# A change to a kernel

A Trainium2 kernel in raw Bass. Each change is traced through the code before it is run; then its result is given, and at the end why.

## The inputs

From the reference program:

~~~python
kernel_name = 'mk_gnn_resnorm_d2_gnn_r8_28f723'
~~~

The reference program's inputs, by name, type and shape:

~~~text
x: float32 [6250, 128]
src: int32 [100000]
dst: int32 [100000]
edge_weight: float32 [100000]
L0_gnn_W1: float32 [128, 128]
L0_gnn_b1: float32 [128]
L0_gnn_W2: float32 [256, 128]
L0_gnn_b2: float32 [128]
L0_gnn_W3: float32 [128, 128]
L0_gnn_b3: float32 [128]
L1_gnn_W: float32 [128, 128]
L1_gnn_b: float32 [128]
~~~

## The kernel

This version passes the check below. Parts that the changes do not touch are left out, as marked.

~~~python
import concourse.bass as bass
from concourse import mybir
from contextlib import ExitStack
P = 128
D = 128
N = 6250
E = 100000
H = -(-N // P)
NP = P * H
HX = -(-H // 4) * 4
GT = 4
GE = GT * P
TA = 2 * GT
PA = 98
T = PA * TA
EP = T * P
G = T // GT
# ... lines 18 to 25 stand in the diff
LASTE = E - (PA - 1) * EPA
CH = 7
CN = CH * P
NORM = [8, 8, 8, 8, 8, 6, 3]
NC = len(NORM)
XL = 16
NBK = H
SL = 3
CK = 2
FR = P
K = T // CK
GK = GT // CK
# ... lines 38 to 40 left out
NF = K
NPAIR = NF + NBK - 1
PU = 20
PL = 10
# ... lines 45 to 55 stand in the diff
THIRD = 1.0 / 3.0
NB = -(-H // GT)
LO = 64
# ... lines 59 to 66 stand in the diff
F32 = mybir.dt.float32
I32 = mybir.dt.int32
U8 = mybir.dt.uint8
BF = mybir.dt.bfloat16
def gnn_kernel(nc, x, src, dst, edge_weight, W1, b1, W2, b2, W3, b3, WL, bL, out):
    ds = bass.ds
    IOA = bass.IndirectOffsetOnAxis
    with ExitStack() as ctx:
        def sb(name, shape, dt=F32):
            return ctx.enter_context(nc.sbuf_tensor(name, shape, dt))
        def psum(name, shape):
            return ctx.enter_context(nc.psum_tensor(name, shape, F32))
        def sem(name):
            return ctx.enter_context(nc.semaphore(name))
        def dram(name, shape, dt=F32):
            return nc.dram_tensor(name, shape, dt, kind="Internal").ap()
        q_tab = dram("q_tab", [NP, D])
        seg_tab = dram("seg_tab", [EP, D])
        p_tab = dram("p_tab", [HX * P, D])
# ... lines 86 to 88 left out
        seg_row_tab = dram("seg_row_tab", [G, 2, GE], U8)
# ... lines 90 to 92 left out
        after = sb("after", [P, P])
# ... lines 94 to 98 left out
        iota_p = sb("iota_p", [P, 1])
        iota_f = sb("iota_f", [P, P])
        node_id = sb("node_id", [P, H])
        diff = sb("diff", [P, P])
# ... lines 103 to 111 stand in the diff
        is_last = sb("is_last", [P, 1])
# ... lines 113 to 130 left out
        qg = whole[:, 3 * HX * D:3 * HX * D + RING * GE].rearrange("p (r t d) -> p r t d", t=GT, d=D)
# ... lines 132 to 146 left out
        blk_t = sb("blk_t", [P, T])
        src_ti = sb("src_ti", [P, T], I32)
        late = sb("late", [P, 2, T])
        w_t, slot_t = late[:, 0, :], late[:, 1, :]
# ... lines 151 to 167 left out
        part = sb("part", [P, max(NORM), 6])
        mv = sb("mv", [P, H, 2])
        std = sb("std", [P, H])
# ... lines 171 to 185 stand in the diff
        begin = sb("begin", [NBK, 1])
# ... lines 187 to 193 left out
        slot_cols = slot_vals[:, :, :].rearrange("p k v -> p (k v)")
        run = sb("run", [P, 2, GE])
        run_e = sb("run_e", [P, UN, GT, D])
        l1 = lambda at, n: whole[:, at:at + n]
        loaded = l1(2 * GT * 132, PL * RW).rearrange("p (r w) -> p r w", w=RW)
        pick = l1(HX * D, 2 * CK * GK * SLOTS).rearrange("p (s j e) -> p s j e", s=2, j=CK)
        fat = l1(HX * D + 2 * GT * SLOTS, RR * RW).rearrange("p (r w) -> p r w", w=RW)
        node_hot = l1(HX * D, PS * SL * P).rearrange("p (r q n) -> p r q n", q=SL, n=P)
        later = junk[0:WIDE, :, :].rearrange("p t d -> p (t d)").bitcast(BF)[:, 0:2 * GK * FR].rearrange("p (s c j) -> p s c j", s=2, c=GK)
# ... lines 203 to 215 stand in the diff
        rel_rows = m1[:, :, :].rearrange("p a e -> p (a e)").bitcast(U8)
# ... lines 217 to 224 left out
        hot = [c for a in (win[:, :, :, :].rearrange("p a t d -> p (a t d)"), oh[:, :, :].rearrange("p a e -> p (a e)"),
# ... lines 226 to 228 left out
        m1_ps = psum("m1_ps", [P, 2, GE])
        z_ps = psum("z_ps", [P, 2, GE])
        t_ps = psum("t_ps", [P, 2, GE])
        s_ps = psum("s_ps", [P, 2, GE])
# ... lines 233 to 239 left out
        COUNT, MANY = GT * NBK, GT * NBK + GK * NBK
        firsts_bank, step_bank = s_ps[0:WIDE, 0, 0:K], s_ps[0:WIDE, 0, 0:K]
        begin_bank, passed_bank = s_ps[0:NBK, 1, 0:1], t_ps[:, 0, 0:NPAIR]
        fat_bank = [z_ps, t_ps]
# ... lines 244 to 250 stand in the diff
        pads_set = sem("pads_set")
        dst_ld, src_ld, w_ld, wt_ld = map(sem, ("dst_ld", "src_ld", "w_ld", "wt_ld"))
        x_ld = [sem(f"x_ld{k}") for k in range(-(-H // XL))]
        consts_a, consts = sem("consts_a"), sem("consts")
        dve_own, counted = sem("dve_own"), sem("counted")
# ... lines 256 to 259 left out
        src_ready, tr_out, tr_copied = sem("src_ready"), sem("tr_out"), sem("tr_copied")
# ... lines 261 to 264 left out
        tile_rows = [sem(f"tile_rows{k}") for k in range(len(edge_rows))]
# ... lines 266 to 276 stand in the diff
        turn_done, passed_ps, pairs_done, blocks_done = map(sem, ("turn_done", "passed_ps", "pairs_done", "blocks_done"))
        fat_zero = sem("fat_zero")
        q_ld = [sem(f"q_ld{s}") for s in range(RING)]
        oh_done, m1_done, relu1, z_done, relu2, run_done, t_done, run_ev = map(
            sem, ("oh_done", "m1_done", "relu1", "z_done", "relu2", "run_done", "t_done", "run_ev"))
# ... lines 282 to 286 left out
        rel_ready, perm_step, perm_ready, vals_ps, vals_in = map(sem, ("rel_ready", "perm_step", "perm_ready", "vals_ps", "vals_in"))
# ... lines 288 to 291 left out
        fat_st = [sem(f"fat_st{s}") for s in range(RR)]
# ... lines 293 to 295 left out
        def grp(i, r, n=UN):
# ... lines 297 to 311 stand in the diff
        node = lambda a: a.rearrange("(h p) d -> p h d", p=P)
        block = ctx.enter_context(nc.Block())
        @block.gpsimd
        def _(pool):
            nc.gpsimd.memset(ident[:], 0.0).then_inc(consts_a, 1)
            nc.gpsimd.memset(shift[:], 0.0).then_inc(consts_a, 1)
# ... lines 318 to 324 stand in the diff
            nc.gpsimd.iota(lasts[:, TA:TA + 1], pattern=[[0, 1]], base=0, channel_multiplier=TA, **kw).then_inc(consts, 1)
# ... lines 326 to 338 stand in the diff
                                    pattern=[[1, P]], channel_multiplier=-1).then_inc(consts, 1)
            nc.gpsimd.affine_select(out=shift[:], in_=shift[:], compare_op=ALU.not_equal, fill=1.0, base=-1,
                                    pattern=[[-1, P]], channel_multiplier=1).then_inc(consts, 1)
            nc.gpsimd.affine_select(out=corner[:], in_=corner[:], compare_op=ALU.not_equal, fill=1.0, base=1 - P,
                                    pattern=[[1, P]], channel_multiplier=P).then_inc(consts, 1)
            pool.wait_ge(consts, CONSTS - 1)
            nc.gpsimd.affine_select(out=diff[:], in_=ident[:], compare_op=ALU.not_equal, fill=-1.0, base=-1,
                                    pattern=[[1, P]], channel_multiplier=-1).then_inc(consts, 1)
# ... lines 347 to 350 left out
            for c in range(CH):
                k = c % len(edge_rows)
                pool.wait_ge(tile_found, c + 1)
                if c >= len(edge_rows):
                    pool.wait_ge(counted, c - len(edge_rows) + 1)
                for h in range(CH):
# ... lines 357 to 372 stand in the diff
            pool.wait_ge(fat_zero, 1)
            for k in range(K):
# ... lines 375 to 378 left out
                pool.indirect_dma_start(tab[:, :], IOA(ap=row_at[0:FR, k:k + 1], axis=0), fat[0:FR, k % RR, :], None).then_inc(fat_st[k % RR], 16)
        @block.sync
        def _(sp):
# ... lines 382 to 398 left out
            for a, sbuf in ((seg_row_tab[:, 0, :], rel_u8), (seg_row_tab[:, 1, :], cont_u8)):
                sp.dma_start(a.rearrange("(p q) e -> p q e", p=PA),
                             sbuf[:, :].rearrange("p (q e) -> p q e", e=GE)).then_inc(tabs_st, 16)
            sp.wait_ge(base_ld, 16)
            sp.dma_start(base_row[:, :], base_tab[:, :]).then_inc(base_ld, 16)
            for k in range(HX // GT):
                sp.wait_ge(pq_sb, 2 * k + 2)
# ... lines 406 to 414 stand in the diff
            bases = {}
            def windows(table, g):
                if g % 2 == 0:
                    _, bases[0] = nc.values_load_multi_w_load_instructions(
                        base_row[0:1, GT * g:GT * (g + 2)], engines=bass.OrderedEngineSet([mybir.EngineType.SP]), min_val=0, max_val=NP,
# ... lines 420 to 444 stand in the diff
                         rel_rows[:, 0:full_rows * P].rearrange("p (j e) -> p j e", e=P)).then_inc(rel_st, 16)
            sp.dma_start(rel_tab[full_rows * P:SL * K, :], rel_rows[0:SL * K - full_rows * P, full_rows * P:(full_rows + 1) * P]).then_inc(rel_st, 16)
# ... lines 447 to 486 left out
        def _(act):
# ... lines 488 to 543 left out
            def relu_2(i, r):
                s = r % 2
                act.wait_ge(z_done, grp(i, r) + 1)
                nc.scalar.activation(z_ps[:, s, :], z_ps[:, s, :], ACT.Relu, bias=bias[:, 2:3]).then_inc(relu2, 1)
            def run_copy(i, r):
                act.wait_ge(t_done, grp(i, r) + 1)
                if old(i, r - UN):
                    act.wait_ge(run_st[r % UN], 16 * i_of(i, r))
                nc.scalar.activation(run_e[:, r % UN, :, :], t_ps[:, r % 2, :].rearrange("p (t d) -> p t d", d=D), ACT.Copy).then_inc(run_ev, 1)
            def store(i, r):
# ... lines 554 to 573 stand in the diff
                nc.scalar.activation(std[:, cols], mv[:, cols, 1], ACT.Sqrt, bias=eps[:]).then_inc(std_done, 1)
# ... lines 575 to 632 left out
        def _(dve):
# ... lines 634 to 738 left out
            places(0, 0, SPLIT * CH, (SPLIT + 1) * CH)
            one_hots(range(SPLIT * CH))
            for c in range(SPLIT + 1, CH):
# ... lines 742 to 779 stand in the diff
                    dve.wait_ge(p_ps, HX // GT)
                    link(V.tensor_scalar(src_hi[:], src_ti[:, 0:T], 8, None, ALU.logical_shift_right))
                    V.tensor_scalar(vals[:, :, 0], rel_t[:], float(RELS), None, ALU.mult)
                if part == 1:
                    V.tensor_scalar(vals[:, :, 1], src_hi[:], 256.0, None, ALU.mult)
                    link(V.scalar_tensor_tensor(vals[:, :, 2], src_hi[:], -256.0, src_ti[:, 0:T], ALU.mult, ALU.add))
                if part == 2:
                    link(V.tensor_copy(w_hi, w_t[:]))
                    link(V.tensor_tensor(w_rest[:], w_t[:], w_hi, ALU.subtract))
# ... lines 789 to 828 stand in the diff
                if old(i, r - 2, RING):
                    dve.wait_ge(t_done, grp(i, r - 2, RING) + 1)
                first = 0.0
# ... lines 832 to 863 stand in the diff
# ... lines 864 to 866 left out
# ... lines 867 to 881 stand in the diff
                link(last)
                for h in range(NORM[c]):
                    last = V.bn_aggr(mv[:, norm_cols[c].start + h, :], part[:, h, :])
                last.then_inc(var_done, 1)
            def scales(n, c):
# ... lines 887 to 889 left out
# ... lines 890 to 896 stand in the diff
# ... lines 897 to 901 left out
            V.tensor_tensor_scan(total[:], lots[:], lots[:], 0.0, ALU.add, ALU.max).then_inc(sums_done, 1)
# ... lines 903 to 907 left out
            V.tensor_scalar(moved[:], moved[:], begin[:, :], None, ALU.add).then_inc(moved_done, 1)
            link(V.tensor_scalar(last_f[:], total[:, K - 1:K], begin[:, :], -1.0, ALU.add, ALU.add))
            link(V.tensor_scalar(last_i[:], last_f[:], 0.0, None, ALU.max))
            link(V.tensor_scalar(last_i[:], last_i[:], 7, None, ALU.logical_shift_right))
# ... lines 912 to 918 stand in the diff
            dve.wait_ge(rel_split, 1)
            V.scalar_tensor_tensor(slot_vals[:, :, 0], rel_f[:], -float(RELS), slot_vals[:, :, 0], ALU.mult, ALU.add).then_inc(rel_split, 1)
# ... lines 921 to 924 left out
            V.tensor_tensor(step_b[LO:WIDE, :], step_bank[LO:WIDE], step_hi[LO:WIDE], ALU.subtract).then_inc(step_done, 1)
# ... lines 926 to 1032 left out
        def _(pe):
# ... lines 1034 to 1118 left out
            for b in range(HX // GT):
                if b >= len(place_ps):
                    pe.wait_ge(p_ev, b - len(place_ps) + 1)
                for j in range(GT):
# ... lines 1123 to 1179 stand in the diff
            pe.wait_ge(tr_copied, 3)
            def second(i, r):
                s = r % 2
                pe.wait_ge(relu1, grp(i, r, RING) + 1)
                if old(i, r - 2, RING):
                    pe.wait_ge(run_done, grp(i, r - 2, RING) + 1)
                mm(z_ps[:, s, :], lhsT=w3[:], rhs=m1[:, s, :], start=True, stop=True).then_inc(z_done, 1)
            def by_edge(i, r):
                s = r % 2
                pe.wait_ge(run_done, grp(i, r, RING) + 1)
                if old(i, r - 2, RING):
                    pe.wait_ge(run_ev, grp(i, r - 2, RING) + 1)
                for j in range(GT):
# ... lines 1193 to 1209 stand in the diff
            mm(begin_bank, lhsT=after[0:NBK, 0:NBK], rhs=total[:, K - 1:K], start=True, stop=True).then_inc(begin_ps, 1)
            pe.wait_ge(moved_done, 1)
            mm(step_bank, lhsT=diff_w[:], rhs=moved[:], start=True, stop=True).then_inc(step_ps, 1)
            pe.wait_ge(turn_done, 1)
            pe.wait_ge(run_ev, G)
            mm(passed_bank, lhsT=ones[0:NBK, :], rhs=passed[:], start=True, stop=True).then_inc(passed_ps, 1)
# ... lines 1216 to 1295 left out
~~~

## The check

Each version is built for the chip and then run in the instruction-level simulator with its race detector on. The run must end, and the outputs must be finite and agree with the reference within bounds. A version can fail by a data race, a semaphore race, a deadlock, NaN or inf, wrong values, a read of memory that it has not written, or a refusal by the build. The simulator fills memory that was never written with NaN and refuses most reads of bytes that still belong to an earlier tile.

## Change 1, to the kernel above

~~~diff
--- before.py
+++ after.py
@@ -18,8 +18,8 @@
 UN = 4
 IT = G // UN
 RING = 3 * UN
-RB = 6
-LATE = 2
+RB = 3 * UN
+AHEAD = 3
 ITR = G // RING
 EPA = TA * P
 LASTN = N - (H - 1) * P
@@ -45,11 +45,9 @@
 PS = 5
 AHEAD = 4
 RR = 8
-SLOT_STEPS = 3
-SB = 4
-ST = SB * GT
+SLOT_STEPS = 5
+ST = 2 * GT
 NV = 6
-PERM_LAG = 6
 PERM_STEPS = 4
 RELS = 8192
 ROUND = 12582912.0
@@ -59,8 +57,8 @@
 WIDE = LO + NBK
 SPLIT = 4
 EPS = 1e-5
-WEIGHTS, CONSTS = 6, 14
-assert sum(NORM) == H and SPLIT * CH % GT == 0 and H == CH * CH and G % UN == 0 and NPAIR % PU == 0 and CK * P + (SL - 1) * NBK <= SL * FR and RR % (2 * GK) == 0 and G % SB == 0 and RING % SB == 0 and N < RELS and 0 < LASTE <= EPA and 0 < LASTN <= P
+WEIGHTS, CONSTS = 6, 13
+assert sum(NORM) == H and SPLIT * CH % GT == 0 and H == CH * CH and G % UN == 0 and NPAIR % PU == 0 and CK * P + (SL - 1) * NBK <= SL * FR and RR % (2 * GK) == 0 and G % 2 == 0 and RING % UN == 0 and UN % 2 == 0 and N < RELS and 0 < LASTE <= EPA and 0 < LASTN <= P
 ALU = mybir.AluOpType
 ACT = mybir.ActivationFunctionType
 AX_X = mybir.AxisListType.X
@@ -103,9 +101,8 @@
         scratch = sb("scratch", [P, NPAIR])
         after_b = sb("after_b", [P, P], BF)
         ones_b = sb("ones_b", [P, P], BF)
-        three_b = sb("three_b", [P, P], BF)
         unit_b = sb("unit_b", [P, GK * NBK], BF)
-        keep = sb("keep", [P, GK, NBK + 1])
+        keep = sb("keep", [P, 2 * GK, NBK + 1])
         after_w = sb("after_w", [NBK, WIDE])
         diff_w = sb("diff_w", [NBK, WIDE])
         step_b = sb("step_b", [WIDE, K], BF)
@@ -171,15 +168,15 @@
         rstd = sb("rstd", [P, H])
         shift_by = sb("shift_by", [P, H])
         eps = sb("eps", [P, 1])
-        row_bc = sb("row_bc", [P, RB, 2 * GE], U8)
+        row_bc = sb("row_bc", [P, UN, 2 * GE], U8)
         win = sb("win", [P, UN, GT, D])
         oh = sb("oh", [P, 2, GE])
         junk = sb("junk", [P, GT, P])
-        blk_oh = sb("blk_oh", [P, 2, GT, NBK], BF)
-        third = sb("third", [P, GK * NBK])
-        rows3 = sb("rows3", [P, GK, NBK + 1])
-        first_b = sb("first_b", [P, 2, GK, NBK + 1], BF)
-        _, picked = (scratch[:, k * GT * NBK:(k + 1) * GT * NBK].rearrange("p (t b) -> p t b", b=NBK) for k in range(2))
+        blk_oh = sb("blk_oh", [P, 4, GT, NBK], BF)
+        third = sb("third", [P, 2, GK * NBK])
+        rows3 = sb("rows3", [P, 2 * GK, NBK + 1])
+        first = sb("first", [P, 2 * GK, NBK + 1])
+        picked = scratch[:, 0:2 * GT * NBK].rearrange("p (t b) -> p t b", b=NBK)
         many = whole[0:NBK, 4 * HX * D:4 * HX * D + K]
         firsts, step_hi = (whole[0:WIDE, 4 * HX * D + k * K:4 * HX * D + (k + 1) * K] for k in (1, 2))
         lots, total, moved, passed = (whole[0:NBK, 3 * HX * D + k * NPAIR:3 * HX * D + k * NPAIR + (K, K, K, NPAIR)[k]] for k in range(4))
@@ -203,13 +200,15 @@
         row_at = sb("row_at", [P, K], I32)
         free0 = 2 * HX * D
         vals = l1(free0, T * NV // 2).bitcast(BF).rearrange("p (t v) -> p t v", v=NV)
-        row_hot = l1(free0 + T * NV // 2, ST * P // 2).bitcast(BF).rearrange("p (t r) -> p t r", r=P)
-        slot_hot = l1(free0 + T * NV // 2 + ST * P // 2, ST * SL * NV // 2).bitcast(BF).rearrange("p (t q v) -> p t q v", q=SL, v=NV)
-        free1 = free0 + T * NV // 2 + ST * P // 2 + ST * SL * NV // 2
+        row_hot = l1(free0 + T * NV // 2, ST * P).bitcast(BF).rearrange("p (s t r) -> p s t r", s=2, r=P)
+        slot_hot = l1(free0 + T * NV // 2 + ST * P, ST * SL * NV).bitcast(BF).rearrange("p (s t q v) -> p s t q v", s=2, q=SL, v=NV)
+        free1 = free0 + T * NV // 2 + ST * P + ST * SL * NV
         src_hi = l1(free1, T).bitcast(I32)
         w_rest = l1(free1 + T, T)
         slot_third, slot_row, slot_q = (l1(free1 + 2 * T + k * ST, ST) for k in range(3))
         q_hot = l1(free1 + 2 * T + 3 * ST, ST * SL).rearrange("p (t q) -> p t q", q=SL)
+        edge_oh = l1(HX * D, 4 * GE).rearrange("p (r e) -> p r e", e=GE)
+        edge_row = l1(HX * D + 4 * GE, RB * GE // 2).bitcast(U8).rearrange("p (r e) -> p r e", e=2 * GE)
         after_l1 = 3 * HX * D + 4 * NPAIR
         comb_i, rel_i = (l1(after_l1 + k * SL * K, SL * K).bitcast(I32) for k in range(2))
         rel_f = l1(after_l1 + 2 * SL * K, SL * K)
@@ -244,7 +243,7 @@
         sum_bank = [a[:, k, 0:D] for a in (m1_ps, z_ps, t_ps) for k in range(2)][:PS]
         VALS = MANY + GK
         VG = GK * SL * NV
-        vals_of = lambda s: s_ps[:, s, VALS:VALS + SB // 2 * VG]
+        vals_bank = s_ps[:, :, VALS:VALS + VG]
         rel_banks = [z_ps[:, 0, :], z_ps[:, 1, :], m1_ps[:, 0, :]]
         lasts_v = lambda c: s_ps[:, c % 2, 0:CH * (TA + 1)].rearrange("p (h k) -> p h k", k=TA + 1)
         end_ps, in_col_ps, col_full_ps = s_ps[:, 1, 0:H], s_ps[:, 0, 0:H], s_ps[:, 0, H:2 * H]
@@ -266,11 +265,10 @@
         start_done, start_next = sem("start_done"), sem("start_next")
         full_done, full_sum = sem("full_done"), sem("full_sum")
         places_done, hot_done, placed_ps, placed = map(sem, ("places_done", "hot_done", "placed_ps", "placed"))
-        row_ld = [sem(f"row_ld{s}") for s in range(RB)]
+        row_ld = [sem(f"row_ld{s}") for s in range(RB // 2)]
         win_ld = [sem(f"win_ld{s}") for s in range(UN)]
         p_ps, p_ev, p_st = map(sem, ("p_ps", "p_ev", "p_st"))
         blk_done, slot_ps, slot_step, slot_done, many_ev = map(sem, ("blk_done", "slot_ps", "slot_step", "slot_done", "many_ev"))
-        first_done, occ_ps = sem("first_done"), sem("occ_ps")
         xw_st = sem("xw_st")
         lots_done, firsts_ps, sums_done, begin_ps, moved_done, step_ps, step_done = map(
             sem, ("lots_done", "firsts_ps", "sums_done", "begin_ps", "moved_done", "step_ps", "step_done"))
@@ -297,15 +295,15 @@
             return n * i + r
         def i_of(i, r, n=UN):
             return n // UN * i + r // UN
+        def pair(i, w, n=RING):
+            return n // 2 * i + w
         def runs(i, r, n=UN):
             return not isinstance(i, int) or 0 <= n * i + r < G
         def old(i, r, n=UN):
             return not isinstance(i, int) or n * i + r >= 0
-        def turn_of(i, r):
-            return RING // SB * i + r // SB
-        ROWS0 = [len(range(r, G, RB)) for r in range(RB)]
+        ROWS0 = [len(range(r, G // 2, RB // 2)) for r in range(RB // 2)]
         WINS0 = [len(range(r, G, UN)) for r in range(UN)]
-        PAIRS0 = [16 * (ROWS0[r] + (IT if r < UN else 0)) for r in range(RB)] + [16 * GT * (WINS0[r] + IT) for r in range(UN)]
+        PAIRS0 = [16 * (ROWS0[r] + (IT if r < UN else 0)) for r in range(RB // 2)] + [16 * GT * (WINS0[r] + IT) for r in range(UN)]
         def batch(b):
             return range(b * GT, min(H, (b + 1) * GT))
         tiles = tab.rearrange("(f p) w -> f p w", p=P)
@@ -318,7 +316,6 @@
             nc.gpsimd.memset(corner[:], 0.0).then_inc(consts_a, 1)
             nc.gpsimd.memset(ones[:], 1.0).then_inc(consts_a, 1)
             nc.gpsimd.memset(eps[:], EPS).then_inc(consts_a, 1)
-            nc.gpsimd.memset(three_b[:], 0.0).then_inc(consts_a, 1)
             kw = dict(allow_small_or_imprecise_dtypes=True)
             nc.gpsimd.iota(chunk_at[:], pattern=[[CN, CH]], base=0, channel_multiplier=0, **kw).then_inc(consts, 1)
             nc.gpsimd.iota(iota_n[:], pattern=[[1, CN]], base=0, channel_multiplier=0, **kw).then_inc(consts, 1)
@@ -326,13 +323,11 @@
             nc.gpsimd.iota(node_id[:], pattern=[[P, H]], base=0, channel_multiplier=1, **kw).then_inc(consts, 1)
             nc.gpsimd.iota(iota_p[:], pattern=[[0, 1]], base=0, channel_multiplier=1, **kw).then_inc(consts, 1)
             nc.gpsimd.iota(iota_f[:], pattern=[[1, P]], base=0, channel_multiplier=0, **kw).then_inc(consts, 1)
-            pool.wait_ge(consts_a, 6)
+            pool.wait_ge(consts_a, 5)
             nc.gpsimd.affine_select(out=ident[:], in_=ident[:], compare_op=ALU.not_equal, fill=1.0, base=0,
                                     pattern=[[-1, P]], channel_multiplier=1).then_inc(consts, 1)
             nc.gpsimd.affine_select(out=is_last[:], in_=ones[:, 0:1], compare_op=ALU.is_ge, fill=0.0, base=1 - NBK,
                                     pattern=[[0, 1]], channel_multiplier=1).then_inc(consts, 1)
-            nc.gpsimd.affine_select(out=three_b[:], in_=three_b[:], compare_op=ALU.not_equal, fill=float(SL), base=0,
-                                    pattern=[[-1, P]], channel_multiplier=1).then_inc(consts, 1)
             nc.gpsimd.affine_select(out=after_b[:], in_=ones[:], compare_op=ALU.is_gt, fill=0.0, base=0,
                                     pattern=[[1, P]], channel_multiplier=-1).then_inc(consts, 1)
             nc.gpsimd.affine_select(out=after[:], in_=ones[:], compare_op=ALU.is_gt, fill=0.0, base=0,
@@ -357,16 +352,17 @@
                     pool.indirect_dma_start(edge_rows[k][:, h, :], None, dst_tab[:, :],
                                             IOA(ap=tile_i[:, c * CH + h:c * CH + h + 1], axis=0)).then_inc(tile_rows[k], 16)
             pool.wait_ge(q_st, 16 * (HX // GT))
-            pool.wait_ge(tr_copied, 1)
-            for g in range(G):
-                if g >= RING:
-                    pool.wait_ge(m1_done, g - RING + 1)
-                for j in range(GT):
-                    t = GT * g + j
-                    pool.indirect_dma_start(qg[:, g % RING, j, :], None, q_tab[:, :], IOA(ap=src_ti[:, t:t + 1], axis=0)).then_inc(q_ld[g % RING], 16)
+            pool.wait_ge(p_ev, HX // GT)
+            for u in range(G // 2):
+                if u >= AHEAD:
+                    pool.wait_ge(m1_done, 2 * (u - AHEAD) + 2)
+                for g in (2 * u, 2 * u + 1):
+                    for j in range(GT):
+                        t = GT * g + j
+                        pool.indirect_dma_start(qg[:, g % RING, j, :], None, q_tab[:, :], IOA(ap=src_ti[:, t:t + 1], axis=0)).then_inc(q_ld[g % RING], 16)
             for s in range(UN):
                 pool.wait_ge(run_st[s], 16 * IT)
-            pool.wait_ge(vals_ps, G)
+            pool.wait_ge(vals_ps, G // 2)
             for h in range(H):
                 pool.indirect_dma_start(rows[:, h, :], None, seg_tab[:, :],
                                         IOA(ap=end_i[:, h:h + 1], axis=0)).then_inc(seg_ld[chunk_of[h]], 16)
@@ -406,9 +402,10 @@
                 b = min(H, (k + 1) * GT)
                 sp.dma_start(node(q_tab[k * GT * P:b * P, :]), q_sb[:, k * GT:b, :]).then_inc(q_st, 16)
             sp.wait_ge(tabs_st, 32)
-            def rows0(g):
-                sp.dma_start(row_bc[:, g % RB, :], seg_row_tab.rearrange("g a e -> g (a e)")[g:g + 1, :]
-                             .to_broadcast([P, 2 * GE])).then_inc(row_ld[g % RB], 16)
+            def rows0(u):
+                a = 2 * u % RB
+                sp.dma_start(edge_row[:, a:a + 2, :].rearrange("p s e -> p (s e)"), seg_row_tab.rearrange("(u s) a e -> u (s a e)", s=2)[u:u + 1, :]
+                             .to_broadcast([P, 4 * GE])).then_inc(row_ld[u % (RB // 2)], 16)
             def rows1(g):
                 sp.dma_start(row_bc[:, g % UN, 0:GK * SLOTS], rel_tab.rearrange("(g k) e -> g (k e)", k=GK * SL)[g:g + 1, :]
                              .to_broadcast([P, GK * SLOTS])).then_inc(row_ld[g % UN], 16)
@@ -420,25 +417,26 @@
                         skip_runtime_bounds_check_because="a count of segments opened before a tile is below the count of nodes")
                 for j in range(GT):
                     sp.dma_start(win[:, g % UN, j, :], table[ds(bases[0][GT * (g % 2) + j], P), :]).then_inc(win_ld[g % UN], 16)
-            sp.wait_ge(counted, CH)
-            for r in range(RB):
-                rows0(r)
             for b in range(HX // GT):
                 sp.wait_ge(p_ev, b + 1)
                 sp.dma_start(p_tab.rearrange("(h p) d -> p h d", p=P)[:, b * GT:(b + 1) * GT, :], p_sb[:, b * GT:(b + 1) * GT, :]).then_inc(p_st, 16)
             sp.wait_ge(p_st, 16 * (HX // GT))
             sp.wait_ge(base_ld, 32)
-            for r in range(UN):
-                windows(p_tab, r)
-            for g in range(G + LATE):
-                if g + UN < G:
-                    sp.wait_ge(m1_done, g + 1)
+            rows0(0)
+            for g in range(UN):
+                windows(p_tab, g)
+            for u in range(1, RB // 2):
+                rows0(u)
+            for v in range(G // 2 + 2):
+                if 2 * v + UN < G:
+                    sp.wait_ge(m1_done, 2 * v + 2)
                     sp.sem_inc(sp_waited, 1)
-                    windows(p_tab, g + UN)
-                if LATE <= g and g - LATE + RB < G:
-                    sp.wait_ge(run_done, g - LATE + 1)
+                    for g in (2 * v + UN, 2 * v + UN + 1):
+                        windows(p_tab, g)
+                if v >= 2 and 2 * (v - 2) + RB < G:
+                    sp.wait_ge(run_done, 2 * (v - 2) + 2)
                     sp.sem_inc(sp_waited, 1)
-                    rows0(g - LATE + RB)
+                    rows0(v - 2 + RB // 2)
             sp.wait_ge(rel_rows_done, len(rel_banks))
             full_rows = SL * K // P
             sp.dma_start(rel_tab[0:full_rows * P, :].rearrange("(j p) e -> p j e", p=P),
@@ -554,20 +552,29 @@
                 act.wait_ge(run_ev, grp(i, r) + 1)
                 act.dma_start(seg_tab.rearrange("(g t e) d -> g e t d", e=P, t=GT)[ds(grp(i, r), 1)].rearrange("a e t d -> (a e) t d"),
                               run_e[:, r % UN, :, :]).then_inc(run_st[r % UN], 16)
-            def many_copy(i, r):
-                act.wait_ge(slot_done, grp(i, r) + 1)
-                nc.scalar.activation(many[:, ds(GK * grp(i, r), GK)], s_ps[0:NBK, r % 2, MANY:MANY + GK], ACT.Copy).then_inc(many_ev, 1)
-            def step0(i, r):
-                for part, lag in ((relu_1, 2), (relu_2, 3), (run_copy, 4), (many_copy, 2), (store, 4)):
-                    if runs(i, r - lag):
-                        part(i, r - lag)
-            for r in range(UN):
-                step0(0, r)
-            with act.Fori(1, IT) as i:
-                for r in range(UN):
-                    step0(i, r)
-            for r in range(4):
-                step0(IT, r)
+            def many_copy(i, w):
+                act.wait_ge(slot_ps, pair(i, w, UN) + 1)
+                nc.scalar.activation(many[:, ds(2 * GK * pair(i, w, UN), 2 * GK)].rearrange("p (s c) -> p s c", s=2),
+                                     s_ps[0:NBK, :, MANY:MANY + GK], ACT.Copy).then_inc(many_ev, 1)
+            def step0(i, w):
+                for h in range(2):
+                    for part, lag in ((relu_1, 1), (relu_2, 2)):
+                        if runs(i, 2 * (w - lag)):
+                            part(i, 2 * (w - lag) + h)
+                if runs(i, 2 * (w - 1)):
+                    many_copy(i, w - 1)
+                for h in range(2):
+                    if runs(i, 2 * (w - 3)):
+                        run_copy(i, 2 * (w - 3) + h)
+                        store(i, 2 * (w - 3) + h)
+            for i in range(2):
+                for w in range(UN // 2):
+                    step0(i, w)
+            with act.Fori(2, IT) as i:
+                for w in range(UN // 2):
+                    step0(i, w)
+            for w in range(3):
+                step0(IT, w)
             def roots(n, c):
                 act.wait_ge(var_done, n * NC + c + 1)
                 cols = norm_cols[c]
@@ -742,38 +749,39 @@
                 count(c)
             places(1, SPLIT * CH, H, H)
             one_hots(range(SPLIT * CH, H))
-            def one_hot(i, r):
-                s = r % 2
-                dve.wait_ge(row_ld[r % RB], 16 * (RING // RB * i + r // RB + 1))
-                if old(i, r - 2, RING):
-                    dve.wait_ge(m1_done, grp(i, r - 2, RING) + 1)
-                V.tensor_scalar(oh[:, s, :], row_bc[:, r % RB, 0:GE], iota_p[:], None, ALU.is_equal).then_inc(oh_done, 1)
-            def block_hot(i, r):
-                s = r % 2
-                if old(i, r - 2, RING):
-                    dve.wait_ge(slot_ps, grp(i, r - 2, RING) + 1)
-                V.tensor_tensor(blk_oh[:, s, :, :], iota_f[:, 0:NBK].unsqueeze(1).to_broadcast([P, GT, NBK]),
-                                blk_t[:, ds(GT * grp(i, r, RING), GT)].unsqueeze(2).to_broadcast([P, GT, NBK]), ALU.is_equal).then_inc(blk_done, 1)
-            def rows_of(i, r):
-                s = r % 2
-                dve.wait_ge(slot_ps, grp(i, r, RING) + 1)
-                V.tensor_scalar(third[:], s_ps[:, s, COUNT:COUNT + GK * NBK], THIRD, ROUND, ALU.mult, ALU.add).then_inc(slot_step, 1)
-            def firsts_of(i, r):
-                step = SLOT_STEPS * grp(i, r, RING)
+            def one_hot(i, w):
+                dve.wait_ge(row_ld[w % (RB // 2)], 16 * (i + w // (RB // 2) + 1))
+                if old(i, 2 * w - UN, RING):
+                    dve.wait_ge(m1_done, 2 * pair(i, w - 2) + 2)
+                a, b = 2 * w % 4, 2 * w % RB
+                V.tensor_scalar(edge_oh[:, a:a + 2, :], edge_row[:, b:b + 2, 0:GE], iota_p[:], None, ALU.is_equal).then_inc(oh_done, 1)
+            def block_hot(i, w):
+                a = 2 * w % 4
+                if old(i, 2 * w - UN, RING):
+                    dve.wait_ge(slot_ps, pair(i, w - 2) + 1)
+                V.tensor_tensor(blk_oh[:, a:a + 2, :, :].rearrange("p s t b -> p (s t) b"), iota_f[:, 0:NBK].unsqueeze(1).to_broadcast([P, 2 * GT, NBK]),
+                                blk_t[:, ds(2 * GT * pair(i, w), 2 * GT)].unsqueeze(2).to_broadcast([P, 2 * GT, NBK]), ALU.is_equal).then_inc(blk_done, 1)
+            def slots_of(i, w):
+                step = SLOT_STEPS * pair(i, w)
+                a = 2 * w % 4
+                dve.wait_ge(slot_ps, pair(i, w) + 1)
+                V.tensor_scalar(third[:, :, :], s_ps[:, :, COUNT:COUNT + GK * NBK], THIRD, ROUND, ALU.mult, ALU.add).then_inc(slot_step, 1)
                 dve.wait_ge(slot_step, step + 1)
-                V.tensor_scalar(rows3[:, :, 1:], third[:, :].rearrange("p (c b) -> p c b", b=NBK), ROUND, None, ALU.subtract
+                V.tensor_scalar(rows3[:, :, 1:], third[:, :, :].rearrange("p s (c b) -> p (s c) b", b=NBK), ROUND, float(SL), ALU.subtract, ALU.mult
                                 ).then_inc(slot_step, 1)
                 dve.wait_ge(slot_step, step + 2)
-                if old(i, r - 2, RING):
-                    dve.wait_ge(occ_ps, grp(i, r - 2, RING) + 1)
-                V.tensor_tensor_scan(first_b[:, r % 2, :, :].rearrange("p c b -> p (c b)"), keep[:, :, :].rearrange("p c b -> p (c b)"),
-                                     rows3[:, :, :].rearrange("p c b -> p (c b)"), 0.0, ALU.mult, ALU.add).then_inc(first_done, 1)
-            def slots_of(i, r):
-                s = r % 2
-                dve.wait_ge(occ_ps, grp(i, r, RING) + 1)
-                V.tensor_tensor(picked[:, :, :], s_ps[:, s, 0:GT * NBK].rearrange("p (t b) -> p t b", b=NBK), blk_oh[:, s, :, :], ALU.mult).then_inc(slot_step, 1)
-                dve.wait_ge(slot_step, SLOT_STEPS * grp(i, r, RING) + SLOT_STEPS)
-                V.tensor_reduce(slot_t[:, ds(GT * grp(i, r, RING), GT)], picked[:, :, :], axis=AX_X, op=ALU.add).then_inc(slot_done, 1)
+                V.tensor_tensor_scan(first[:, :, :].rearrange("p c b -> p (c b)"), keep[:, :, :].rearrange("p c b -> p (c b)"),
+                                     rows3[:, :, :].rearrange("p c b -> p (c b)"), 0.0, ALU.mult, ALU.add).then_inc(slot_step, 1)
+                dve.wait_ge(slot_step, step + 3)
+                for s in range(2):
+                    last = V.tensor_tensor(picked[:, GT * s:GT * (s + 1), :].rearrange("p (c t) b -> p c t b", t=CK),
+                                           s_ps[:, s, 0:GT * NBK].rearrange("p (c t b) -> p c t b", t=CK, b=NBK),
+                                           first[:, GK * s:GK * (s + 1), 0:NBK].unsqueeze(2).to_broadcast([P, GK, CK, NBK]), ALU.add)
+                last.then_inc(slot_step, 1)
+                dve.wait_ge(slot_step, step + 4)
+                V.tensor_tensor(picked[:, :, :], picked[:, :, :], blk_oh[:, a:a + 2, :, :].rearrange("p s t b -> p (s t) b"), ALU.mult).then_inc(slot_step, 1)
+                dve.wait_ge(slot_step, step + 5)
+                V.tensor_reduce(slot_t[:, ds(2 * GT * pair(i, w), 2 * GT)], picked[:, :, :], axis=AX_X, op=ALU.add).then_inc(slot_done, 1)
             def values_split(part):
                 w_hi, w_mid = vals[:, :, 3], vals[:, :, 4]
                 if part == 0:
@@ -789,40 +797,31 @@
                 if part == 3:
                     link(V.tensor_copy(w_mid, w_rest[:]))
                     link(V.tensor_tensor(vals[:, :, 5], w_rest[:], w_mid, ALU.subtract))
-            def batch_of_slots(i, r):
-                return slot_t[:, ds(ST * turn_of(i, r), ST)]
-            def slot_thirds(i, r):
-                dve.wait_ge(slot_done, grp(i, r, RING) + SB)
-                V.tensor_scalar(slot_third[:], batch_of_slots(i, r), -1.0, THIRD, ALU.add, ALU.mult).then_inc(perm_step, 1)
-            def slot_rows(i, r):
-                dve.wait_ge(perm_step, PERM_STEPS * turn_of(i, r) + 1)
+            def slots_placed(i, w):
+                step = PERM_STEPS * pair(i, w)
+                s = w % 2
+                at = slot_t[:, ds(ST * pair(i, w), ST)]
+                dve.wait_ge(slot_done, pair(i, w) + 1)
+                V.tensor_scalar(slot_third[:], at, -1.0, THIRD, ALU.add, ALU.mult).then_inc(perm_step, 1)
+                dve.wait_ge(perm_step, step + 1)
                 V.tensor_scalar(slot_row[:], slot_third[:], ROUND, ROUND, ALU.add, ALU.subtract).then_inc(perm_step, 1)
-            def slot_columns(i, r):
-                dve.wait_ge(perm_step, PERM_STEPS * turn_of(i, r) + 2)
-                V.scalar_tensor_tensor(slot_q[:], slot_row[:], -float(SL), batch_of_slots(i, r), ALU.mult, ALU.add).then_inc(perm_step, 1)
-            def slot_hots(i, r):
-                dve.wait_ge(perm_step, PERM_STEPS * turn_of(i, r) + 3)
+                dve.wait_ge(perm_step, step + 2)
+                V.scalar_tensor_tensor(slot_q[:], slot_row[:], -float(SL), at, ALU.mult, ALU.add).then_inc(perm_step, 1)
+                if old(i, 2 * (w - 2), RING):
+                    dve.wait_ge(vals_ps, pair(i, w - 2) + 1)
+                V.tensor_tensor(row_hot[:, s, :, :], iota_f[:, :].unsqueeze(1).to_broadcast([P, ST, P]),
+                                slot_row[:, :].unsqueeze(2).to_broadcast([P, ST, P]), ALU.is_equal)
+                dve.wait_ge(perm_step, step + 3)
                 V.tensor_tensor(q_hot[:, :, :], iota_f[:, 0:SL].unsqueeze(1).to_broadcast([P, ST, SL]),
                                 slot_q[:, :].unsqueeze(2).to_broadcast([P, ST, SL]), ALU.is_equal).then_inc(perm_step, 1)
-            def slot_values(i, r):
-                dve.wait_ge(perm_step, PERM_STEPS * turn_of(i, r) + 4)
-                if old(i, r - SB, RING):
-                    dve.wait_ge(vals_ps, SB * turn_of(i, r))
-                V.tensor_tensor(slot_hot[:, :, :, :], vals[:, ds(ST * turn_of(i, r), ST), :].unsqueeze(2).to_broadcast([P, ST, SL, NV]),
-                                q_hot[:, :, :].unsqueeze(3).to_broadcast([P, ST, SL, NV]), ALU.mult)
-            def group_rows(i, r):
-                k = r % SB
-                if old(i, r - SB, RING):
-                    dve.wait_ge(vals_ps, grp(i, r - SB, RING) + 1)
-                V.tensor_tensor(row_hot[:, GT * k:GT * (k + 1), :], iota_f[:, :].unsqueeze(1).to_broadcast([P, GT, P]),
-                                slot_row[:, GT * k:GT * (k + 1)].unsqueeze(2).to_broadcast([P, GT, P]), ALU.is_equal).then_inc(perm_ready, 1)
-            def values_sum(i, r, s):
-                dve.wait_ge(vals_ps, grp(i, r, RING) + SB - 1 + s)
-                of_turn = slot_cols[:, ds(2 * SL * GK * SB * turn_of(i, r), 2 * SL * GK * SB)]
-                V.tensor_reduce(of_turn.rearrange("p (m s c) -> p m s c", s=2, c=2 * SL * GK)[:, :, s, :],
-                                vals_of(s).rearrange("p (m c v) -> p m c v", m=SB // 2, v=NV // 2), axis=AX_X, op=ALU.add).then_inc(vals_in, 1)
-            def turns(i, r):
-                return r % SB == 0 and runs(i, r, RING)
+                dve.wait_ge(perm_step, step + 4)
+                V.tensor_tensor(slot_hot[:, s, :, :, :], vals[:, ds(ST * pair(i, w), ST), :].unsqueeze(2).to_broadcast([P, ST, SL, NV]),
+                                q_hot[:, :, :].unsqueeze(3).to_broadcast([P, ST, SL, NV]), ALU.mult).then_inc(perm_ready, 1)
+            def values_sum(i, w):
+                dve.wait_ge(vals_ps, pair(i, w) + 1)
+                n = 2 * SL * GK
+                V.tensor_reduce(slot_cols[:, ds(2 * n * pair(i, w), 2 * n)].rearrange("p (s c) -> p s c", s=2),
+                                vals_bank.rearrange("p s (c v) -> p s c v", v=NV // 2), axis=AX_X, op=ALU.add).then_inc(vals_in, 1)
             def scan(i, r):
                 s = r % 2
                 dve.wait_ge(relu2, grp(i, r, RING) + 1)
@@ -832,32 +831,20 @@
                 if old(i, r - 1, RING):
                     dve.wait_ge(run_done, grp(i, r, RING))
                     first = run[:, 1 - s, GE - 1:GE]
-                V.tensor_tensor_scan(run[:, s, :], row_bc[:, r % RB, GE:2 * GE], z_ps[:, s, :], first, ALU.mult, ALU.max).then_inc(run_done, 1)
-            def step0(i, r):
-                b = r - PERM_LAG
-                if runs(i, r - 1, RING):
-                    one_hot(i, r - 1)
-                if runs(i, r - 4, RING):
-                    scan(i, r - 4)
-                if runs(i, r - 2, RING):
-                    slots_of(i, r - 2)
-                if runs(i, r - 1, RING):
-                    rows_of(i, r - 1)
-                for bank in range(2):
-                    if turns(i, b - SB + 1 - bank):
-                        values_sum(i, b - SB + 1 - bank, bank)
-                if runs(i, r - 1, RING):
-                    firsts_of(i, r - 1)
-                if runs(i, r, RING):
-                    block_hot(i, r)
-                if turns(i, b):
-                    slot_thirds(i, b)
-                    slot_rows(i, b)
-                    slot_columns(i, b)
-                    slot_hots(i, b)
-                    slot_values(i, b)
-                if runs(i, b, RING):
-                    group_rows(i, b)
+                V.tensor_tensor_scan(run[:, s, :], edge_row[:, r % RB, GE:2 * GE], z_ps[:, s, :], first, ALU.mult, ALU.max).then_inc(run_done, 1)
+            def step0(i, w):
+                if runs(i, 2 * (w - 3), RING):
+                    values_sum(i, w - 3)
+                if runs(i, 2 * (w - 1), RING):
+                    slots_of(i, w - 1)
+                if runs(i, 2 * (w - 2), RING):
+                    for h in range(2):
+                        scan(i, 2 * (w - 2) + h)
+                if runs(i, 2 * (w + 1), RING):
+                    one_hot(i, w + 1)
+                    block_hot(i, w + 1)
+                if runs(i, 2 * (w - 1), RING):
+                    slots_placed(i, w - 1)
             V.memset(after_w[:], 0.0)
             link(V.memset(diff_w[:], 0.0))
             for a in (0, LO):
@@ -867,15 +854,18 @@
             by_tile(2, [rel_t[:, :]])
             link(V.tensor_scalar(blk_i[:], src_ti[:, 0:T], 7, None, ALU.logical_shift_right))
             link(V.tensor_copy(blk_t[:], blk_i[:]))
-            for r in range(RING):
-                step0(0, r)
-                if r < PERM_LAG - 2:
-                    values_split(r)
+            for k in range(4):
+                values_split(k)
+            dve.wait_ge(p_st, 16 * (HX // GT))
+            one_hot(0, 0)
+            block_hot(0, 0)
+            for w in range(RING // 2):
+                step0(0, w)
             with dve.Fori(1, ITR) as i:
-                for r in range(RING):
-                    step0(i, r)
-            for r in range(G - RING * ITR + PERM_LAG + SB + 1):
-                step0(ITR, r)
+                for w in range(RING // 2):
+                    step0(i, w)
+            for w in range((G - RING * ITR) // 2 + 3):
+                step0(ITR, w)
             def moments(c, v):
                 for h in range(NORM[c]):
                     last = V.bn_stats(part[:, h, :], v[:, h, :])
@@ -890,7 +880,7 @@
                 V.scalar_tensor_tensor(shift_by[:, cols], mv[:, cols, 0], -1.0, rstd[:, cols], ALU.mult, ALU.mult).then_inc(rstd_done, 1)
             dve.wait_ge(m1_done, G)
             dve.wait_ge(t_done, G)
-            dve.wait_ge(many_ev, G)
+            dve.wait_ge(many_ev, G // 2)
             link(V.tensor_scalar(many[:], many[:], 1.0, THIRD, ALU.add, ALU.mult))
             V.tensor_scalar(lots[:], many[:], ROUND, ROUND, ALU.add, ALU.subtract).then_inc(lots_done, 1)
             dve.wait_ge(lots_done, 1)
@@ -912,7 +902,7 @@
             link(V.tensor_copy(last_f[:], last_i[:]))
             link(V.tensor_tensor(turn[:], last_f[:], iota_p[0:NBK, :], ALU.add))
             V.tensor_scalar(passed[:], iota_n[0:NBK, 0:NPAIR], turn[:, :], None, ALU.is_gt).then_inc(turn_done, 1)
-            dve.wait_ge(vals_in, 2 * G // SB)
+            dve.wait_ge(vals_in, G // 2)
             link(V.tensor_copy(comb_i[:], slot_vals[:, :, 0]))
             link(V.tensor_scalar(rel_i[:], comb_i[:], RELS.bit_length() - 1, None, ALU.logical_shift_right))
             V.tensor_copy(rel_f[:], rel_i[:]).then_inc(rel_split, 1)
@@ -1123,57 +1113,49 @@
                     h = b * GT + j
                     last = nc.tensor.transpose(place_ps[b % len(place_ps)][:, j * P:(j + 1) * P], compact_T[0][:, h * P:(h + 1) * P], ident[:])
                 last.then_inc(p_ps, 1)
-            def values(i, r):
-                k, s = r % SB, r % 2
-                behind = grp(i, r + PERM_LAG - 2, RING) + 1
-                if isinstance(i, int):
-                    behind = min(G, behind)
-                pe.wait_ge(slot_done, behind)
-                pe.wait_ge(many_ev, behind)
-                if old(i, r - SB, RING):
-                    pe.wait_ge(vals_in, 2 * turn_of(i, r) - 1 + s)
-                pe.wait_ge(perm_ready, grp(i, r, RING) + 1)
-                of_chunk = vals_of(s)[:, k // 2 * VG:(k // 2 + 1) * VG].rearrange("p (c v) -> p c v", c=GK)
-                for c in range(GK):
-                    for j in range(CK):
-                        t = GT * k + CK * c + j
-                        last = mm(of_chunk[:, c, :], lhsT=row_hot[:, t, :], rhs=slot_hot[:, t, :, :].rearrange("p q v -> p (q v)"),
-                                  start=j == 0, stop=j == CK - 1)
+            def values(i, w):
+                if old(i, 2 * (w - 1), RING):
+                    pe.wait_ge(vals_in, pair(i, w - 1) + 1)
+                pe.wait_ge(perm_ready, pair(i, w) + 1)
+                for s in range(2):
+                    of_chunk = vals_bank[:, s, :].rearrange("p (c v) -> p c v", c=GK)
+                    for c in range(GK):
+                        for j in range(CK):
+                            t = GT * s + CK * c + j
+                            last = mm(of_chunk[:, c, :], lhsT=row_hot[:, w % 2, t, :], rhs=slot_hot[:, w % 2, t, :, :].rearrange("p q v -> p (q v)"),
+                                      start=j == 0, stop=j == CK - 1)
                 last.then_inc(vals_ps, 1)
-            def slots(i, r):
-                s = r % 2
-                pe.wait_ge(blk_done, grp(i, r, RING) + 1)
-                if old(i, r - 2, RING):
-                    pe.wait_ge(slot_done, grp(i, r - 2, RING) + 1)
-                    pe.wait_ge(many_ev, grp(i, r - 2, RING) + 1)
-                by_chunk = blk_oh[:, s, :, :].rearrange("p (c t) b -> p t c b", t=CK)
-                flat = blk_oh[:, s, :, :].rearrange("p t b -> p (t b)")
-                occ = s_ps[:, s, 0:GT * NBK]
-                count = s_ps[:, s, COUNT:COUNT + GK * NBK].rearrange("p (c b) -> p c b", b=NBK)
-                mm(count, lhsT=ones_b[:], rhs=by_chunk[:, 0], start=True, stop=False)
-                mm(count, lhsT=ones_b[:], rhs=by_chunk[:, 1], start=False, stop=False)
-                mm(count, lhsT=ones_b[:], rhs=unit_b[:, :].rearrange("p (c b) -> p c b", b=NBK), start=False, stop=True)
-                for c in range(GK):
-                    for j in range(CK):
-                        mm(s_ps[0:NBK, s, MANY + c:MANY + c + 1], lhsT=blk_oh[:, s, CK * c + j, :], rhs=ones_b[:, 0:1], start=j == 0, stop=j == CK - 1)
-                mm(occ, lhsT=after_b[:], rhs=flat, start=True, stop=False)
-                mm(occ.rearrange("p (c t b) -> p t c b", t=CK, b=NBK)[:, 1], lhsT=ones_b[:], rhs=by_chunk[:, 0], start=False, stop=False).then_inc(slot_ps, 1)
-            def firsts_added(i, r):
-                s = r % 2
-                pe.wait_ge(first_done, grp(i, r, RING) + 1)
-                occ = s_ps[:, s, 0:GT * NBK].rearrange("p (c t b) -> p c t b", t=CK, b=NBK)
-                mm(occ, lhsT=three_b[:], rhs=first_b[:, s, :, 0:NBK].unsqueeze(2).to_broadcast([P, GK, CK, NBK]), start=False, stop=True).then_inc(occ_ps, 1)
+            def slots(i, w):
+                pe.wait_ge(blk_done, pair(i, w) + 1)
+                if old(i, 2 * (w - 1), RING):
+                    pe.wait_ge(slot_done, pair(i, w - 1) + 1)
+                    pe.wait_ge(many_ev, pair(i, w - 1) + 1)
+                for s in range(2):
+                    hot = blk_oh[:, 2 * w % 4 + s, :, :]
+                    by_chunk = hot.rearrange("p (c t) b -> p t c b", t=CK)
+                    flat = hot.rearrange("p t b -> p (t b)")
+                    occ = s_ps[:, s, 0:GT * NBK]
+                    count = s_ps[:, s, COUNT:COUNT + GK * NBK].rearrange("p (c b) -> p c b", b=NBK)
+                    mm(count, lhsT=ones_b[:], rhs=by_chunk[:, 0], start=True, stop=False)
+                    mm(count, lhsT=ones_b[:], rhs=by_chunk[:, 1], start=False, stop=False)
+                    mm(count, lhsT=ones_b[:], rhs=unit_b[:, :].rearrange("p (c b) -> p c b", b=NBK), start=False, stop=True)
+                    for c in range(GK):
+                        for j in range(CK):
+                            mm(s_ps[0:NBK, s, MANY + c:MANY + c + 1], lhsT=hot[:, CK * c + j, :], rhs=ones_b[:, 0:1], start=j == 0, stop=j == CK - 1)
+                    mm(occ, lhsT=after_b[:], rhs=flat, start=True, stop=False)
+                    last = mm(occ.rearrange("p (c t b) -> p t c b", t=CK, b=NBK)[:, 1], lhsT=ones_b[:], rhs=by_chunk[:, 0], start=False, stop=True)
+                last.then_inc(slot_ps, 1)
             def gathered(i, r):
                 s = r % 2
                 pe.wait_ge(q_ld[r % RING], 16 * GT * (i + r // RING + 1))
                 pe.wait_ge(win_ld[r % UN], 16 * GT * (i_of(i, r, RING) + 1))
-                pe.wait_ge(oh_done, grp(i, r, RING) + 1)
+                pe.wait_ge(oh_done, pair(i, r // 2) + 1)
                 if old(i, r - 2, RING):
                     pe.wait_ge(relu1, grp(i, r - 2, RING) + 1)
                 for j in range(GT):
                     c = slice(j * P, (j + 1) * P)
                     mm(m1_ps[:, s, c], lhsT=qg[:, r % RING, j, :], rhs=ident[:], start=True, stop=False)
-                    last = mm(m1_ps[:, s, c], lhsT=win[:, r % UN, j, :], rhs=oh[:, s, c], start=False, stop=True)
+                    last = mm(m1_ps[:, s, c], lhsT=win[:, r % UN, j, :], rhs=edge_oh[:, r % UN, c], start=False, stop=True)
                 last.then_inc(m1_done, 1)
             pe.wait_ge(late_ld, 32)
             pe.wait_ge(placed, H)
@@ -1193,17 +1175,22 @@
                     c = slice(j * P, (j + 1) * P)
                     last = nc.tensor.transpose(t_ps[:, s, c], run[:, s, c], ident[:])
                 last.then_inc(t_done, 1)
-            def step0(i, r):
-                for part, lag in ((gathered, 2), (firsts_added, 2), (values, PERM_LAG + 1), (slots, 1), (second, 3), (by_edge, 4)):
-                    if runs(i, r - lag, RING):
-                        part(i, r - lag)
-            for r in range(RING):
-                step0(0, r)
+            def step0(i, w):
+                for part, lag in ((gathered, 0), (second, 1), (by_edge, 2)):
+                    if runs(i, 2 * (w - lag), RING):
+                        for h in range(2):
+                            part(i, 2 * (w - lag) + h)
+                if runs(i, 2 * (w - 2), RING):
+                    values(i, w - 2)
+                if runs(i, 2 * w, RING):
+                    slots(i, w)
+            for w in range(RING // 2):
+                step0(0, w)
             with pe.Fori(1, ITR) as i:
-                for r in range(RING):
-                    step0(i, r)
-            for r in range(G - RING * ITR + PERM_LAG + 1):
-                step0(ITR, r)
+                for w in range(RING // 2):
+                    step0(i, w)
+            for w in range((G - RING * ITR) // 2 + 2):
+                step0(ITR, w)
             pe.wait_ge(lots_done, 1)
             mm(firsts_bank, lhsT=after_w[:], rhs=lots[:], start=True, stop=True).then_inc(firsts_ps, 1)
             pe.wait_ge(sums_done, 1)
~~~

### Trace

1. Hunks in order.
- Constants: RB 12, `AHEAD = 3`, SLOT_STEPS 5, ST 8, CONSTS 13; SB and PERM_LAG go.
- `three_b` is dropped; `keep`, `blk_oh`, `third` and `rows3` widen to pairs; `first` is fp32; `row_bc` has UN slots.
- `row_hot` and `slot_hot` become two-slot; new `edge_oh` and `edge_row` sit at `HX * D` in `whole`.
- `vals_bank` is columns VALS.. of both `s_ps` banks.
- `row_ld` has 6 semaphores; `first_done` and `occ_ps` go.
- Pool: consts_a 5; gathers by pair, after p_ev.
- SP: `rows0` loads pairs, the `counted` wait goes, and the window/row loop runs by pair.
- ACT: `many_copy` by pair now waits `slot_ps`, not `slot_done`.
- DVE: `one_hot`, `block_hot`, `slots_of`, `slots_placed`, `values_sum` by pair, with a new order in `step0`; final waits become `G // 2`.
- PE: `values` and `slots` by pair; `firsts_added` goes; new order in `step0`.

2. Sizes. T = 784, G = 196, so 98 pairs; RING = 12 gives 6 pairs a trip, ITR = 16, remainder 4 groups. `edge_oh` has 2048 words and `edge_row` 12*512/2 = 3072: together 5120 of HX*D = 6656. From free0: 2352 + 1024 + 144 + 1568 + 24 + 24 = 5136 words, below 6656, so it stops short of `qg`. `row_hot` viewed in bf16 is 2048 = 2*8*128; `slot_hot` is 288 = 2*8*3*6. Every view matches its range.

3. Does the second `AHEAD = 4` break the gathers? It is assigned later and wins. Pair u reuses the slots of pair u-6 and waits for `2 * (u - 4) + 2` = every m1 of pair u-4. That is stricter than needed, and m1 of pair u-4 does not depend on pair u, so no cycle arises.

4. Constants semaphores. Removing the `three_b` memset takes consts_a from 6 to 5, and removing its select takes CONSTS from 14 to 13. The counts agree.

5. Rows and windows. SP waits `p_st` for all 13 batches before `rows0(0)`; DVE waits the same before `one_hot(0, 0)`. If `p_sb` is the earlier owner of that region, these close it; its declaration is left out. At v = 2, SP waits run_done 2 and issues `rows0(6)` over pair 0's slots. At v = 0 it waits m1_done 2 and fills windows 4 and 5. The last row load is v = 93, rows0(97), and the last window v = 95, groups 194 and 195. `row_ld[w % 6]` waits for i + w//6 + 1 loads: pair 6 waits for 32 on semaphore 0. The counts hold.

6. DVE trip ends. `one_hot` covers pair 0 before the loop, 1..6 in trip 0, 7..96 in the dynamic loop, 97 in the tail. The tail has 5 steps, so `values_sum` reaches w = 4, pair 97. The PE tail has 4 steps; `values` reaches pair 97 at w = 3. The ACT tail at IT = 49 has 3 steps; run_copy covers pairs 95 to 97. Nothing is dropped.

7. `edge_oh` reuse: pair w writes rows 2w%4 after `m1_done` for pair w-2, and PE reads `edge_oh[:, r % UN, c]`, the same rows. `blk_oh` reuse waits slot_ps of pair w-2. Both are ordered.

8. `s_ps` is where waits vanished. Old `values` waited on `slot_done` and `many_ev` "behind"; old `many_copy` waited on `slot_done`. New columns are 0..196 occ, 196..294 count, 294..296 many, 296..332 vals: each of the two banks holds all four. The Trainium skill's PSUM page states that two engines must not be in one bank and quadrant at once, even at disjoint columns and even read against read, so column separation does not help.

9. Can PE `values(w-2)` meet DVE `slots_of(w-1)`? In PE step w, `by_edge` of pair w-2 precedes it and waits `run_done`; DVE issues that scan after `slots_of(w-1)` in the same step. VectorE is FIFO, and the completion of the scan follows it. Ordered.

10. Can `values(w-2)` meet ACT `many_copy(w-1)`? In steady state `by_edge` waits run_ev of pair w-3, which ACT issues after `many_copy(w-1)`. At w = 2, `old(0, r - 2, RING)` is false for groups 0 and 1, so that wait is absent. PE's remaining waits reach only relu2 of pair 0, which ACT issues before `many_copy(1)`. So `values(0)`, writing both banks, and `many_copy(1)`, reading both, are unordered once.

11. Can PE `slots(w)` meet DVE `values_sum(w-2)`? PE step w issues `values` of pair w-2, then `slots(w)`. `slots(w)` waits blk_done of pair w, slot_done of pair w-1, many_ev of pair w-1; none involves `vals_in` of pair w-2. DVE step w+1 starts with `values_sum`, waiting only `vals_ps` of pair w-2, and only afterwards does `slots_of(w)` wait `slot_ps`. Take w = 2: after vals_ps reaches 1, PE's `mm(count, ...)` writes and DVE's reduce reads `s_ps` banks 0 and 1 with no edge either way. The removed code placed `rows_of`, with its `slot_ps` wait, before `values_sum`, which supplied the edge. This recurs on nearly every pair.

12. ACT `many_copy` against DVE `slots_of`. Both now start from the same event: `act.wait_ge(slot_ps, pair(i, w, UN) + 1)` and `dve.wait_ge(slot_ps, pair(i, w) + 1)`. ACT reads partitions 0..48 of both banks while DVE reads all partitions of both. For pair 0 no later wait separates them. It is read against read, which the skill page counts as a collision.

13. Pool's `tr_copied` wait was replaced by `p_ev`. Whether p_ev implies the `src_ti` copy depends on left-out lines, so no verdict rests on it. Dropping `counted` on SP likewise touches only left-out owners of the region.

14. Values arithmetic. `rows3` is now multiplied by 3 before the scan and `first` is added on DVE, replacing the `three_b` matmul; the picked product then selects the block. The result is the same. The scan over `keep` is equally wide, 4*50 columns. Operands are legal: each VectorE instruction has at most one PSUM input.

15. Weighing. Buffers, trip counts and semaphore totals close, and no cycle appears. The unordered bank accesses of step 11 and step 12 do not close: a PE write beside a DVE read on the same banks, and ACT reads beside DVE reads. Step 12's is met first, at pair 0; step 11's is the stronger, with a writer. The forecast is a data race of the PSUM-bank kind, with a remaining chance that only overlapping bytes, or overlaps that actually occur, are reported.

Verdict before the run: it fails with a data race (chance of passing: 27 in 100).

### Result

The version failed with a data race.

~~~text
PsumBankConflict: PSUM bank conflict (core 0): Activation READ(s_ps) and the earlier DVE READ(s_ps) both use PSUM bank 6, partitions 0-31, and nothing orders them: the earlier instruction is DVE instruction #213 and engine Activation is only synchronized with DVE instructions through #210.
Prior Instruction I-19733 : DVE TensorScalarPtr wait:S[slot_ps]>=1 out=[dt.float32@third_set:[[196, 128], [1, 196]]] in=[dt.float32@s_ps_set+196:[[1024, 128], [512, 2], [1, 98]], 0.3333333333333333, 12582912] op0=AluOpType.mult reverse0=False op1=AluOpType.add reverse1=False apply_transpose=False is_tensor_scalar_addr=False is_scalar_tensor_tensor=False is_tensor_tensor_scan=False negate_second_output=False  update:S[slot_step]++1
Current Instruction I-18112 : ACT Activation wait:S[slot_ps]>=1 out=[dt.float32@whole_set+26624:[[28160, 49], [1, 4]]] in=[dt.float32@s_ps_set+294:[[1024, 49], [512, 2], [1, 2]], 0, 1, 0] func=ActivationFunctionType.Copy  update:S[many_ev]++1
~~~

## Trying a fix

Step 12 found it: DVE #213 is `slots_of`'s first read, while Activation's `many_copy` knows DVE only through #210; both await `slot_ps` and use bank 6, partitions 0-31. The patch orders these reads and also closes steps 10 and 11.

~~~diff
--- before.py
+++ after.py
@@ -554,5 +554,7 @@
                               run_e[:, r % UN, :, :]).then_inc(run_st[r % UN], 16)
             def many_copy(i, w):
-                act.wait_ge(slot_ps, pair(i, w, UN) + 1)
+                act.wait_ge(slot_done, pair(i, w, UN) + 1)
+                if old(i, 2 * (w - 2), UN):
+                    act.wait_ge(vals_in, pair(i, w - 2, UN) + 1)
                 nc.scalar.activation(many[:, ds(2 * GK * pair(i, w, UN), 2 * GK)].rearrange("p (s c) -> p s c", s=2),
                                      s_ps[0:NBK, :, MANY:MANY + GK], ACT.Copy).then_inc(many_ev, 1)
@@ -834,8 +836,8 @@
                 V.tensor_tensor_scan(run[:, s, :], edge_row[:, r % RB, GE:2 * GE], z_ps[:, s, :], first, ALU.mult, ALU.max).then_inc(run_done, 1)
             def step0(i, w):
+                if runs(i, 2 * (w - 1), RING):
+                    slots_of(i, w - 1)
                 if runs(i, 2 * (w - 3), RING):
                     values_sum(i, w - 3)
-                if runs(i, 2 * (w - 1), RING):
-                    slots_of(i, w - 1)
                 if runs(i, 2 * (w - 2), RING):
                     for h in range(2):
@@ -1117,4 +1119,8 @@
                 if old(i, 2 * (w - 1), RING):
                     pe.wait_ge(vals_in, pair(i, w - 1) + 1)
+                behind = pair(i, w + 1) + 1
+                if isinstance(i, int):
+                    behind = min(G // 2, behind)
+                pe.wait_ge(many_ev, behind)
                 pe.wait_ge(perm_ready, pair(i, w) + 1)
                 for s in range(2):
~~~

Per step, the banks pass from `slots` through `slots_of`, `values_sum` and `many_copy` to `values`, then the next `slots`. Each added wait names work whose producers precede it, so no cycle appears; `min(G // 2, behind)` caps the tail at 98. Space totals are unchanged. The remaining risk is a second fault in left-out lines, likely in reused regions or the later phase's counts, which the early stop could have hidden. Chance of passing: 74 in 100.

The patched version passed the check.

The pass shows that the simulator found no conflict or deadlock with all three edits together; no edit was run alone, and nothing was run on a chip. The patch cures the fault rather than hiding it, because the bank reads are now ordered. It gives up the overlap of `many_copy` with `slots_of`, and `many_copy` must also wait for an earlier `values_sum`. By the printed waits, steps 10 and 11 are closed too.

## Why change 1 failed

The rule is on the Trainium skill's PSUM page: two engines must not use one bank and quadrant at once, read against read included. Before the change, `many_copy` waited on `slot_done`, which the last reduce of `slots_of` increments after its bank reads.

By that page, an overlap on a chip raises `PSUM_COLLISION`, and colliding reads mostly return wrong data; whether these two reads overlap there was not run.

The trace in hindsight. Step 12 decided the case, and step 15 rightly said that its pair is met first, though it called step 11's the stronger.

The first result stopped before it could report steps 10 and 11, but both follow from the printed waits. In the patched version `values_sum` comes after `slots_of`, whose `slot_ps` wait puts it after the PE writes. `values` waits `many_ev` up to `behind`, which supplies the missing wait at w = 2.

The trace missed one more pair: in the failed version `many_copy` of pair w, released by `slot_ps`, is also unordered with `values_sum` of pair w-2, which waits only for `vals_ps`. With `values_sum` moved behind `slots_of`, the `slot_done` wait alone would not order that pair; the added `vals_in` wait in `many_copy` does.

Steps 5 and 13 left open who owned the region of `whole` before and what `p_ev` implies, since those lines are left out. The patched version leaves those lines as they were and passes, so the simulator found no fault there.

To carry over. When a change moves the wait of a PSUM access, or its place in the program, list every access by another engine to the same bank and quadrant and check that some chain of waits still orders each pair, reads and disjoint columns included.
